# A change to a kernel

A Trainium2 kernel in raw Bass. Each change is traced through the code before it is run; then its result is given, and at the end why.

## The inputs

The reference program's inputs, by name, type and shape:

~~~text
x: float32 [32, 32, 128]
ctx_1024: float32 [32, 257, 128]
L0_xattn_wq: float32 [128, 128]
L0_xattn_bq: float32 [128]
L0_xattn_wk: float32 [128, 128]
L0_xattn_bk: float32 [128]
L0_xattn_wv: float32 [128, 128]
L0_xattn_bv: float32 [128]
L0_xattn_wo: float32 [128, 128]
L0_xattn_bo: float32 [128]
L0_attn_WA: float32 [128, 128]
L0_attn_WB: float32 [128, 128]
L0_attn_WAf: float32 [128, 128]
L0_attn_WBf: float32 [128, 128]
L0_attn_w1: float32 [1, 128]
L0_attn_w2: float32 [1, 128]
L0_attn_b: float32 [1]
L0_attn_Wc: float32 [1, 128]
L0_ffn_gate_kernel: float32 [128, 8]
L0_ffn_w0: float32 [8, 128, 512]
L0_ffn_w1: float32 [8, 128, 512]
L0_ffn_wo: float32 [8, 512, 128]
~~~

## The kernel

This version passes the check below. Parts that the changes do not touch are left out, as marked.

~~~python
from contextlib import ExitStack
import concourse.bass as bass
from concourse import mybir
F32 = mybir.dt.float32
F32R = mybir.dt.float32r
BF16 = mybir.dt.bfloat16
F16 = mybir.dt.float16
I32 = mybir.dt.int32
U32 = mybir.dt.uint32
ALU = mybir.AluOpType
ACT = mybir.ActivationFunctionType
AX = mybir.AxisListType
B, SQ, D = 32, 32, 128
SKV = 257
KEYS = 256
H, HD = 16, 8
G, J = 4, 4
TOK = B * SQ
NT = TOK // 128
BPT = 128 // SQ
E, F, FC = 8, 512, 4
HALF = TOK // 2
HT = NT // 2
TOPK = 2
SLOT_TILES = (TOPK * TOK + E * 127) // 128
SLOT_BUFS = 6
Y_BUFS = 4
LATE = 2
STORED = SLOT_TILES - LATE
TABLE_ROWS = TOPK * TOK
ROW = D + 2
EPS = 1e-5
Q_SCALE = float(HD) ** -0.5
W_Q, W_K, W_V, W_O, W_B, W_BF = (slice(n * D, (n + 1) * D) for n in range(6))
V_BQ, V_BK, V_BV, V_W1, V_W2, V_B = (slice(n, n + 1) for n in range(6))
KV_BUFS, CTX_BUFS = 4, 3
GROUPS = ((0, 3), (3, 6), (6, 8))
HEAD_GROUPS = ((0, 1), (1, 4), (4, 6), (6, 8))
LATE_TILES = (4, 8)
def build(nc, x, ctx_keys, ctx_last, weights, mix_back, vectors, rows, gate, w01, wo, out):
    with ExitStack() as stack:
        def sb(name, shape, dt=F32):
            return stack.enter_context(nc.sbuf_tensor(name, shape, dt))
        def sem(name):
            return stack.enter_context(nc.semaphore(name))
        x_tok = sb("x_tok", [128, NT, D])
        x1_tok = sb("x1_tok", [128, NT, D])
        x2_tok = sb("x2_tok", [128, NT, D])
        w_sb = sb("w_sb", [128, 6 * D])
        vec_sb = sb("vec_sb", [128, 6])
# ... lines 51 to 73 left out
        ctx_sb = [sb(f"ctx_sb{n}", [128, BPT, KEYS]) for n in range(CTX_BUFS)]
# ... lines 75 to 101 left out
        before = sb("before", [128, 128], BF16)
# ... lines 103 to 119 left out
        at_slot = sb("at_slot", [128, TOPK * NT, 128], F16)
        slot_row = sb("slot_row", [128, SLOT_TILES], U32)
        tile_after = sb("tile_after", [1, SLOT_TILES, E])
        tile_expert_f = sb("tile_expert_f", [1, SLOT_TILES])
        tile_expert = sb("tile_expert", [1, SLOT_TILES], I32)
        rows_tok = sb("rows_tok", [128, NT, TOPK, ROW])
        empty_row = sb("empty_row", [128, ROW])
        w01_sb = sb("w01_sb", [128, E, 2, F])
        wo_sb = sb("wo_sb", [128, E, FC, D])
        table_loader = sb("table_loader", [128, 1])
        slot_sb = [sb(f"slot_sb{n}", [128, ROW]) for n in range(SLOT_BUFS)]
        slot_meta = sb("slot_meta", [128, SLOT_TILES, 2])
        slot_ft = [sb(f"slot_ft{n}", [128, 128]) for n in range(2)]
        silu_sb = [sb(f"silu_sb{n}", [128, F]) for n in range(2)]
        w01_now = [sb(f"w01_now{n}", [128, 2, F]) for n in range(2)]
        hid_ft = [sb(f"hid_ft{n}", [128, FC, 128]) for n in range(2)]
        y_sb = [sb(f"y_sb{n}", [128, D]) for n in range(Y_BUFS)]
        y_row = [sb(f"y_row{n}", [128, 1], U32) for n in range(Y_BUFS)]
        planes_sb = [pt_sb[c][:].rearrange("p t (n d) -> p (t n) d", d=D) for c in range(TOPK)]
        token_no = sb("token_no", [128, NT, 128])
        late_token = [sb(f"late_token{n}", [128, 1]) for n in range(LATE)]
        late_at = [sb(f"late_at{n}", [128, NT, 128]) for n in range(LATE)]
        out_sb = norm_tok
        zero_rows = sb("zero_rows", [128, D])
        planes = nc.dram_tensor("planes", (TOPK * TOK, D), F32).ap()
        table = nc.dram_tensor("table", (TABLE_ROWS + 1, ROW), F32).ap()
        bank = [stack.enter_context(nc.psum_tensor(f"bank{n}", [128, 512], F32)) for n in range(8)]
        s_bank = bank[0:4]
# ... lines 148 to 154 left out
        expert_in, table_stored = sem("expert_in"), sem("table_stored")
        slot_in = [sem(f"slot_in{n}") for n in range(SLOT_BUFS)]
        y_stored = [sem(f"y_stored{n}") for n in range(Y_BUFS)]
        plane_in = [sem(f"plane_in{n}") for n in range(2 * TOPK)]
        planes_added, sum_ready, out_done = sem("planes_added"), sem("sum_ready"), sem("out_done")
# ... lines 160 to 165 left out
        masks_ready, scales_ready, scale_rows_ready, spread_done, spread_read, att_ready = (
            sem(n) for n in ("masks_ready", "scales_ready", "scale_rows_ready", "spread_done", "spread_read", "att_ready"))
        slot_turned, slot_ft_ready, gate_half_done, up_half_done, silu_ready, hid_ready = (
            sem(n) for n in ("slot_turned", "slot_ft_ready", "gate_half_done", "up_half_done",
                             "silu_ready", "hid_ready"))
        meta_kept = sem("meta_kept")
        token_no_ready, zero_ready, planes_cleared, late_at_ready, late_spread = (
            sem(n) for n in ("token_no_ready", "zero_ready", "planes_cleared", "late_at_ready", "late_spread"))
        gate_w_ready, up_w_ready, y_done, y_ready = (
            sem(n) for n in ("gate_w_ready", "up_w_ready", "y_done", "y_ready"))
# ... lines 176 to 198 left out
        block = stack.enter_context(nc.Block())
        def tile(t):
            return slice(t * 128, (t + 1) * 128)
        def half(n):
            return slice(n * HALF, (n + 1) * HALF)
        def half_tiles(n):
            return slice(n * HT, (n + 1) * HT)
        def group(g):
            return range(*GROUPS[g])
        def group_tiles(g):
            return slice(*GROUPS[g])
        def group_tokens(g):
            return slice(128 * GROUPS[g][0], 128 * GROUPS[g][1])
        def group_batches(g):
            return slice(BPT * GROUPS[g][0], BPT * GROUPS[g][1])
        def group_columns(g):
            return slice(0, 128 * len(group(g)))
        wo_bank, mixed_bank = (bank[6], bank[3], bank[2]), (bank[5], bank[6], bank[7])
        turn1_bank, turn2_bank = (bank[0], bank[1], bank[4]), (bank[3], bank[0], bank[1])
        logits_bank = (bank[2], bank[3], bank[4])
        def z_batches(g):
            return z_ft[:, group_tokens(g)].rearrange("p (b q) -> p b q", q=SQ)
        def mixed(g, t):
            return mixed_bank[g][:, (D + 1) * t:(D + 1) * (t + 1)]
        def y_stores(s):
            return 16 * (s // Y_BUFS + 1)
        def late_step(b):
            i = LATE_TILES[0] + (b - 1) // 2
            if b < 1 or i >= LATE_TILES[1]:
                return None, None
            return ("turn", "queries")[(b - 1) % 2], i
        def slot_loads(s):
            return 16 * (s // SLOT_BUFS + 1)
        @block.sync
        def _(sp):
            sp.dma_start(x_tok[:, 0, :], x[tile(0), :]).then_inc(x_in[0], 16)
            sp.dma_start(vec_sb[:], vectors).then_inc(vec_in, 16)
            sp.dma_start(x_tok[:, 1:NT, :], x[128:TOK, :].rearrange("(t p) d -> p t d", p=128)).then_inc(x_in[1], 16)
            sp.dma_start(ctx_sb[0][:, 1:BPT, :], ctx_keys[:, 1:BPT, :]).then_inc(ctx_in[0], 16)
            for i in range(1, CTX_BUFS):
                sp.dma_start(ctx_sb[i][:], ctx_keys[:, BPT * i:BPT * (i + 1), :]).then_inc(ctx_in[i], 16)
            sp.dma_start(row_sb[:], rows.partition_broadcast(128)).then_inc(row_in, 16)
            sp.dma_start(gate_sb[:], gate).then_inc(gate_in, 16)
            sp.dma_start(mix_back_sb[:], mix_back).then_inc(mix_in, 16)
            sp.wait_ge(empty_ready, 1)
            sp.dma_start(table[TABLE_ROWS:TABLE_ROWS + 1, :], empty_row[0:1, :]).then_inc(table_stored, 16)
            sp.wait_ge(zero_ready, 1)
            sp.dma_start(w01_sb[:, 0, :, :], w01[0]).then_inc(expert_in, 16)
            sp.dma_start(wo_sb[:, 0, :, :], wo[0]).then_inc(expert_in, 16)
            for i in range(1, B // BPT):
                if i >= CTX_BUFS:
                    sp.wait_ge(kv_done, BPT * (i - CTX_BUFS + 1))
                    sp.dma_start(ctx_sb[i % CTX_BUFS][:], ctx_keys[:, BPT * i:BPT * (i + 1), :]
                                 ).then_inc(ctx_in[i % CTX_BUFS], 16)
                sp.dma_start(w01_sb[:, i, :, :], w01[i]).then_inc(expert_in, 16)
                sp.dma_start(wo_sb[:, i, :, :], wo[i]).then_inc(expert_in, 16)
            for c in range(TOPK):
                sp.dma_start(planes[TOK * c:TOK * (c + 1), :].rearrange("(p t) d -> p t d", t=NT),
                             zero_rows[:].unsqueeze(1).to_broadcast([128, NT, D])).then_inc(planes_cleared, 16)
            for g in range(len(GROUPS)):
                for c in range(TOPK):
                    if c == 1:
                        sp.wait_ge(twin_ready, g + 1)
                    sp.wait_ge(top_w_ready, TOPK * g + c + 1)
                    tokens = group_tokens(g)
                    sp.dma_start(table[TOK * c + tokens.start:TOK * c + tokens.stop, :].rearrange("(t p) r -> p t r", p=128),
                                 rows_tok[:, group_tiles(g), c, :]).then_inc(table_stored, 16)
            for s in range(STORED - Y_BUFS, STORED):
                sp.wait_ge(y_stored[s % Y_BUFS], y_stores(s))
            for n in range(2):
                for c in range(TOPK):
                    sp.dma_start(planes_sb[c][:, half_tiles(n), :],
                                 planes[TOK * c:TOK * (c + 1), :].rearrange("(p t) d -> p t d", t=NT)[:, half_tiles(n), :]
                                 ).then_inc(plane_in[TOPK * n + c], 16)
            for n in range(2):
                sp.wait_ge(sum_ready, n + 1)
                sp.dma_start(out[half(n), :].rearrange("(t p) d -> p t d", p=128), out_sb[:, half_tiles(n), :]
                             ).then_inc(out_done, 16)
            sp.wait_ge(out_done, 16 * 2)
        @block.gpsimd
        def _(pool):
            steps = [0]
            def own(ins):
                steps[0] += 1
                ins.then_inc(pool_step, 1)
                pool.wait_ge(pool_step, steps[0])
# ... lines 285 to 301 left out
            def late_normalise(i):
                pool.tensor_scalar(norm_tok[:, i, :], x_tok[:, i, :], mean_var[:, i, 0:1], rstd[:, i:i + 1],
                                   ALU.subtract, ALU.mult).then_inc(late_normed, 1)
# ... lines 305 to 356 left out
            def residual(i):
                pool.wait_ge(row_in, 16)
                pool.wait_ge(x_in[min(i, 1)], 16)
                pool.tensor_tensor(x1_tok[:, i, :], x_tok[:, i, :], row_sb[:, 0, :], ALU.add).then_inc(xbo_ready, 1)
            def last_key(b):
                if b >= KV_BUFS:
                    pool.wait_ge(scores_done, G * (b - KV_BUFS + 1))
                pool.tensor_copy(kv_sb[b % KV_BUFS][:, 0, KEYS:SKV], k_last[:, b:b + 1]).then_inc(k_last_ready, 1)
# ... lines 365 to 376 left out
            def keep_last(b):
                pool.wait_ge(probs_ready, G * (b + 1))
                pool.tensor_copy(sum_last[:, 1, b, :], p_sb[b % 2][:, :, KEYS]).then_inc(last_kept, 1)
            def add_heads(b):
                pool.wait_ge(o_masked_ready, b + 1)
                m, h = o_masked[b % 2], o_half[b % 2]
                pool.tensor_tensor(h[:], m[:, 0:2, :], m[:, 2:4, :], ALU.add).then_inc(o_half_ready, 1)
                pool.wait_ge(o_half_ready, b + 1)
                pool.tensor_tensor(o_ft[:, SQ * b:SQ * (b + 1)], h[:, 0, :], h[:, 1, :], ALU.add).then_inc(o_added, 1)
# ... lines 386 to 399 left out
            for b in range(B + 2):
# ... lines 401 to 408 left out
                if b >= 2:
                    add_heads(b - 2)
                if b % BPT == 1 and BPT < b < B:
                    spread_scales(b // BPT - 1)
                if b in (0, 3):
                    head_inverse_roots(2 + b // 3)
                if b < 2 * (NT - LATE_TILES[0]) and b % 2 == 0:
                    late_normalise(LATE_TILES[0] + b // 2)
                if b % BPT == 2 and 2 <= b // BPT < 5:
                    mix_constants(b // BPT - 2)
                if b % BPT in (0, 3) and 2 <= b // BPT < 6:
                    residual(2 * (b // BPT - 2) + b % BPT // 3)
            inverse_roots(1)
# ... lines 422 to 428 left out
            for g in range(len(GROUPS)):
                t = group_tiles(g)
                pool.wait_ge(normed[g], 2)
                pool.tensor_copy(rows_tok[:, t, 1, 0:D], rows_tok[:, t, 0, 0:D]).then_inc(twin_ready, 1)
            def gather(s):
                pool.indirect_dma_start(slot_sb[s % SLOT_BUFS][:], None, table,
                                        bass.IndirectOffsetOnAxis(slot_row[:, s:s + 1], 0)
                                        ).then_inc(slot_in[s % SLOT_BUFS], 16)
            pool.wait_ge(in_tile_ready, 1)
            ne = [128, TOPK, NT, SLOT_TILES]
            pool.tensor_tensor(row_in_tile[:].rearrange("p (c t) s -> p c t s", c=TOPK), in_tile[:],
                               row_back[:].unsqueeze(3).to_broadcast(ne), ALU.mult).then_inc(row_in_tile_ready, 1)
            pool.wait_ge(table_stored, 16 * (TOPK * len(GROUPS) + 1))
            pool.wait_ge(slot_row_ready, 1)
            for s in range(SLOT_BUFS):
                gather(s)
            last_row = pool.to_reg(TOPK * TOK - 1)
            pool.wait_ge(planes_cleared, 16 * TOPK)
            for s in range(STORED):
                pool.wait_ge(y_ready, s + 1)
                pool.indirect_dma_start(
                    planes, bass.IndirectOffsetOnAxis(y_row[s % Y_BUFS][:], 0), y_sb[s % Y_BUFS][:], None,
                    bounds_check=last_row, oob_is_err=False).then_inc(y_stored[s % Y_BUFS], 16)
                if s + SLOT_BUFS < SLOT_TILES:
                    pool.wait_ge(slot_turned, s + 1)
                    pool.wait_ge(meta_kept, s + 1)
                    gather(s + SLOT_BUFS)
            for n in range(2):
                t = half_tiles(n)
                for c in range(TOPK):
                    pool.wait_ge(plane_in[TOPK * n + c], 16)
                pool.tensor_tensor(planes_sb[1][:, t, :], planes_sb[0][:, t, :], planes_sb[1][:, t, :], ALU.add
                                   ).then_inc(planes_added, 1)
        @block.scalar
        def _(act):
            def normalise(nth, g, src, dst):
                act.wait_ge(shift_ready, 2 * (nth - 1) + g + 1)
                for t in group(g):
                    last = act.activation(dst[:, t, :], src[:, t, :], ACT.Identity, scale=rstd[:, t:t + 1],
                                          bias=shift[:, t:t + 1])
                last.then_inc(normed[g], 1)
            def shifted_features(g):
                act.wait_ge(norm_turned[g], 1)
                act.wait_ge(mix_ready, 4)
                u = turn1_bank[g][:, group_columns(g)].rearrange("p (b q) -> p b q", q=SQ)
                act.activation(z_batches(g)[:, :, 1:SQ], u[:, :, 1:SQ], ACT.Copy).then_inc(z_ready[g], 1)
                act.activation(end_ft[:, group_batches(g), SQ - 1:SQ], u[:, :, SQ - 1:SQ], ACT.Copy)
                act.activation(first_ft[:, group_batches(g), 0:1], u[:, :, 0:1], ACT.Copy).then_inc(edges_ready[g], 1)
            def gates(g):
                act.wait_ge(mixed_done, g + 1)
                columns = mixed_bank[g][:, 0:(D + 1) * len(group(g))].rearrange("p (t c) -> p t c", c=D + 1)[:, :, D]
                act.activation(gamma[:, group_tiles(g)], columns, ACT.Sigmoid, bias=vec_sb[:, V_B]).then_inc(gamma_ready, 1)
            def features(g):
                act.wait_ge(norm_turned[g], 2)
                act.activation(norm_ft[:, group_tokens(g)], turn2_bank[g][:, group_columns(g)], ACT.Copy
                               ).then_inc(norm_ft_ready[g], 1)
            act.dma_start(w_sb[:], weights).then_inc(w_in, 16)
            act.dma_start(last_sb[:], ctx_last).then_inc(last_in, 16)
            act.dma_start(ctx_sb[0][:, 0, :], ctx_keys[:, 0, :]).then_inc(ctx_first_in, 16)
            act.wait_ge(pool_step, 1)
            act.activation(table_loader[:], minus_half[:, 0:1], ACT.Exp)
            def head_normalise(n):
                act.wait_ge(head_shift, n + 1)
                for t in range(*HEAD_GROUPS[n]):
                    last = act.activation(norm_tok[:, t, :], x_tok[:, t, :], ACT.Identity, scale=rstd[:, t:t + 1],
                                          bias=shift[:, t:t + 1])
                last.then_inc(head_normed[n], 1)
            def head_features(n, src):
                act.wait_ge(head_turned, n + 1)
                t = slice(128 * HEAD_GROUPS[n][0], 128 * HEAD_GROUPS[n][1])
                act.activation(norm_ft[:, t], src, ACT.Copy).then_inc(head_ft_ready, 1)
            head_normalise(0)
            head_features(0, pt_bank[0][:, 0:128])
            act.wait_ge(vec_in, 16)
            act.wait_ge(kl_done, 1)
            act.activation(k_last[:], s_bank[0][:, 0:B], ACT.Identity, bias=vec_sb[:, V_BK])
            act.activation(v_last[:], s_bank[0][:, B:2 * B], ACT.Copy).then_inc(kl_ready, 1)
            def softmax(b):
                if b >= 2:
# ... lines 508 to 513 left out
            def turned(b):
                for t in range(2):
                    act.wait_ge(pt_done, 2 * b + t + 1)
                    if b >= 2:
                        act.wait_ge(pv_done, b - 1)
                    act.activation(pt_sb[b % 2][:, t, :], pt_bank[t][:], ACT.Copy).then_inc((pt0_ready, pt1_ready)[t], 1)
            head_normalise(1)
            for b in range(B + 1):
# ... lines 522 to 527 left out
            act.activation(table_loader[:], minus_half[:, 0:1], ACT.Sigmoid)
            normalise(1, 0, x1_tok, norm_tok)
            shifted_features(0)
            normalise(1, 1, x1_tok, norm_tok)
            shifted_features(1)
            gates(0)
            gates(1)
            normalise(2, 0, x2_tok, rows_tok[:, :, 0, 0:D])
            gates(2)
            features(0)
            normalise(2, 1, x2_tok, rows_tok[:, :, 0, 0:D])
            features(1)
            for g in range(len(GROUPS)):
                act.wait_ge(top_ready, g + 1)
                for c in range(TOPK):
                    act.activation(rows_tok[:, group_tiles(g), c, D], top_d[:, group_tiles(g)], ACT.Sigmoid,
                                   scale=1.0 - 2.0 * c).then_inc(top_w_ready, 1)
            act.activation(table_loader[:], minus_half[:, 0:1], ACT.Silu)
            def slot_features(s):
                act.wait_ge(slot_turned, s + 1)
                if s >= 2:
                    act.wait_ge(up_half_done, s - 1)
                act.activation(slot_ft[s % 2][:], bank[7][:, 0:128], ACT.Copy).then_inc(slot_ft_ready, 1)
            def gate_weights(s):
                expert = act.value_load(tile_expert[0:1, s:s + 1], min_val=0, max_val=E - 1)
                if s >= 2:
                    act.wait_ge(gate_half_done, s - 1)
                act.activation(w01_now[s % 2][:, 0, :], w01_sb[:, bass.ds(expert, 1), 0, :].rearrange("p e f -> p (e f)"),
                               ACT.Copy).then_inc(gate_w_ready, 1)
            act.wait_ge(expert_in, 32 * E)
            act.wait_ge(tile_expert_ready, 1)
            gate_weights(0)
            slot_features(0)
            for s in range(SLOT_TILES):
                if s + 1 < SLOT_TILES:
                    slot_features(s + 1)
                act.wait_ge(gate_half_done, s + 1)
                if s >= 2:
                    act.wait_ge(hid_ready, s - 1)
                act.activation(silu_sb[s % 2][:], bank[s % 2][:], ACT.Silu).then_inc(silu_ready, 1)
                if s + 1 < SLOT_TILES:
                    gate_weights(s + 1)
        @block.tensor
        def _(pe):
            def keep_clock_up(products, free_bank):
                for _ in range(products):
                    pe.matmul(free_bank[:], ident[:], w_sb[:, 0:512], start=True, stop=True)
            def turn(nth, g, src, dst):
                pe.wait_ge(normed[g], nth)
                for n, t in enumerate(group(g)):
                    last = pe.transpose(dst[:, tile(n)], src[:, t, :], ident[:])
                last.then_inc(norm_turned[g], 1)
            def keep_warm(products):
                for _ in range(products):
                    pe.matmul(bank[3][:, 0:128], ident[:], ident[:], start=True, stop=True)
            def head_turn(n, dst):
                pe.wait_ge(head_normed[n], 1)
                first = HEAD_GROUPS[n][0]
                for t in range(*HEAD_GROUPS[n]):
                    last = pe.transpose(dst[:, tile(t - first)], norm_tok[:, t, :], ident[:])
                last.then_inc(head_turned, 1)
            def head_queries(n, dst):
                pe.wait_ge(head_ft_ready, n + 1)
                t = slice(128 * HEAD_GROUPS[n][0], 128 * HEAD_GROUPS[n][1])
                pe.matmul(dst, w_sb[:, W_Q], norm_ft[:, t], start=True, stop=True).then_inc(head_q_done, 1)
            def keys_values(b):
# ... lines 594 to 596 left out
                if b == 0:
                    pe.wait_ge(ctx_first_in, 16)
                else:
                    pe.wait_ge(ctx_in[i % CTX_BUFS], 16 * (i // CTX_BUFS + 1))
                ctx = ctx_sb[i % CTX_BUFS]
                pe.matmul(kv_bank[:, 0:KEYS], w_sb[:, W_K], ctx[:, k, :], start=True, stop=True)
                for t in range(2):
                    last = pe.matmul(kv_bank[:, KEYS + 128 * t:KEYS + 128 * (t + 1)], ctx[:, k, tile(t)],
                                     w_sb[:, W_V], start=True, stop=True)
                last.then_inc(kv_done, 1)
# ... lines 607 to 659 left out
            def output_product(g):
                pe.wait_ge(att_ready, GROUPS[g][1])
                for n, t in enumerate(group(g)):
                    last = pe.matmul(wo_bank[g][:, tile(n)], att_ft[:, tile(t)], w_sb[:, W_O], start=True, stop=True)
                last.then_inc(wo_done, 1)
            def mix_vectors():
                pe.wait_ge(mix_in, 16)
                pe.matmul(bank[6][:, 384:385], mix_back_sb[:, 0, :], vec_sb[:, V_W1], start=True, stop=True)
                pe.matmul(bank[6][:, 385:386], mix_back_sb[:, 1, :], vec_sb[:, V_W2], start=True, stop=True
                          ).then_inc(vectors_done, 1)
            def mix(g, tiles):
                for t in tiles:
                    i = GROUPS[g][0] + t
                    b = slice(BPT * i, BPT * (i + 1))
                    if t == 0:
                        pe.wait_ge(z_ready[g], 1)
                    for m in range(2):
                        pe.matmul(mixed(g, t), z_ft[:, 128 * i + m:128 * (i + 1) + m], mix_sb[:, m, :],
                                  start=(m == 0), stop=False)
                    if t == 0:
                        pe.wait_ge(edges_ready[g], 1)
                    pe.matmul(mixed(g, t)[:, D:D + 1], first_ft[:, b, :].rearrange("p b q -> p (b q)"), vec_sb[:, V_W1],
                              start=False, stop=False, skip_group_check=True)
                    last = pe.matmul(mixed(g, t), end_ft[:, b, :].rearrange("p b q -> p (b q)"), end_sb[:],
                                     start=False, stop=True)
                if i == GROUPS[g][1] - 1:
                    last.then_inc(mixed_done, 1)
            def logits(g):
                pe.wait_ge(norm_ft_ready[g], 1)
                for n, t in enumerate(group(g)):
                    last = pe.matmul(logits_bank[g][:, E * n:E * (n + 1)], norm_ft[:, tile(t)], gate_sb[:],
                                     start=True, stop=True)
                last.then_inc(logits_done, 1)
# ... lines 693 to 706 left out
            for b in range(B):
# ... lines 708 to 716 left out
                if b >= 1:
                    weigh_values(b - 1)
                else:
                    head_queries(1, o_bank[:, 0:384])
            output_product(1)
            weigh_values(B - 1)
            pe.wait_ge(o_masked_ready, B)
            spread(NT - 1)
            output_product(2)
            keep_clock_up(1, bank[5])
            turn(1, 0, norm_tok, turn1_bank[0])
            pe.wait_ge(mix_ready, 5)
            mix(0, range(0, 2))
            turn(1, 2, norm_tok, turn1_bank[2])
            turn(1, 1, norm_tok, turn1_bank[1])
            mix(0, range(2, 3))
            mix(1, range(3))
            mix(2, range(2))
            pe.wait_ge(gate_in, 16)
            rows = rows_tok[:, :, 0, 0:D]
            turn(2, 0, rows, turn2_bank[0])
            keep_clock_up(1, bank[4])
            logits(0)
            keep_clock_up(1, bank[4])
            turn(2, 1, rows, turn2_bank[1])
            turn(2, 2, rows, turn2_bank[2])
            logits(1)
            logits(2)
# ... lines 745 to 764 left out
            for n in range(2):
                pe.matmul(bank[(4, 6)[n]][:], ident[:], x2_tok[:, half_tiles(n), :].rearrange("p t d -> p (t d)"),
                          start=True, stop=False, skip_group_check=True)
            def turn_slots(s):
                pe.wait_ge(slot_in[s % SLOT_BUFS], slot_loads(s))
                if s >= 1:
                    pe.wait_ge(slot_ft_ready, s)
                pe.transpose(bank[7][:, 0:128], slot_sb[s % SLOT_BUFS][:, 0:D], ident[:]).then_inc(slot_turned, 1)
            def half_hidden(s, m):
                if m == 0:
                    pe.wait_ge(slot_ft_ready, s + 1)
                pe.wait_ge((gate_w_ready, up_w_ready)[m], s + 1)
                if s >= 2:
                    pe.wait_ge((silu_ready, hid_ready)[m], s - 1)
                for c in range(FC):
                    last = pe.matmul(bank[2 * m + s % 2][:, tile(c)], w01_now[s % 2][:, m, tile(c)], slot_ft[s % 2][:],
                                     start=True, stop=True)
                last.then_inc((gate_half_done, up_half_done)[m], 1)
            def project(s):
                pe.wait_ge(hid_ready, s + 1)
                if s >= 1:
                    pe.wait_ge(y_ready, s)
                for c in range(FC):
                    last = pe.matmul(bank[5][:, 0:D], hid_ft[s % 2][:, c, :],
                                     wo_sb[:, bass.ds(expert[s], 1), c, :].rearrange("p e d -> p (e d)"),
                                     start=(c == 0), stop=(c == FC - 1))
                last.then_inc(y_done, 1)
            def spread_late(s):
                pe.wait_ge(late_at_ready, s - STORED + 1)
                pe.wait_ge(y_ready, s + 1)
                for n in range(2):
                    for t in range(HT):
                        last = pe.matmul(bank[(4, 6)[n]][:, tile(t)], late_at[s - STORED][:, HT * n + t, :],
                                         y_sb[s % Y_BUFS][:], start=False, stop=(s == SLOT_TILES - 1), skip_group_check=True)
                    last.then_inc(late_spread, 1)
            pe.wait_ge(tile_expert_ready, 1)
            pe.wait_ge(expert_in, 32 * E)
            expert = {}
            def load_expert(s):
                expert[s] = pe.value_load(tile_expert[0:1, s:s + 1], min_val=0, max_val=E - 1)
            load_expert(0)
            turn_slots(0)
            for s in range(SLOT_TILES):
                half_hidden(s, 0)
                if s + 1 < SLOT_TILES:
                    load_expert(s + 1)
                if s + 1 < SLOT_TILES:
                    turn_slots(s + 1)
                half_hidden(s, 1)
                if s >= 1:
                    project(s - 1)
                if s > STORED:
                    spread_late(s - 1)
            project(SLOT_TILES - 1)
            spread_late(SLOT_TILES - 1)
        @block.vector
        def _(dve):
            steps = [0]
            def own(ins):
                steps[0] += 1
                ins.then_inc(dve_step, 1)
                dve.wait_ge(dve_step, steps[0])
            def row_sums(g, src):
                for t in group(g):
                    last = dve.bn_stats(stats[:, t, :], src[:, t, :])
                steps[0] += 1
                last.then_inc(dve_step, 1)
            def variances(g):
                dve.wait_ge(dve_step, steps[0])
                for t in group(g):
                    last = dve.bn_aggr(mean_var[:, t, :], stats[:, t, :])
                own(last)
                t = group_tiles(g)
                if g < len(GROUPS) - 1:
                    dve.tensor_scalar(minus_mean[:, t], mean_var[:, t, 0], -1.0, None, ALU.mult)
                dve.tensor_scalar(var_eps[:, t], mean_var[:, t, 1], EPS, None, ALU.add).then_inc(var_ready, 1)
            def normalise(nth, src, dst):
                dve.wait_ge(rstd_ready, nth)
                for t in group(2):
                    last = dve.tensor_scalar(dst[:, t, :], src[:, t, :], mean_var[:, t, 0:1],
                                             rstd[:, t:t + 1], ALU.subtract, ALU.mult)
                last.then_inc(normed[2], 1)
            def shifted_features(g):
                dve.wait_ge(norm_turned[g], 1)
                dve.wait_ge(mix_ready, 4)
                u = turn1_bank[g][:, group_columns(g)].rearrange("p (b q) -> p b q", q=SQ)
                dve.tensor_copy(z_batches(g)[:, :, 1:SQ], u[:, :, 1:SQ]).then_inc(z_ready[g], 1)
                dve.tensor_copy(end_ft[:, group_batches(g), SQ - 1:SQ], u[:, :, SQ - 1:SQ])
                dve.tensor_copy(first_ft[:, group_batches(g), 0:1], u[:, :, 0:1]).then_inc(edges_ready[g], 1)
            def features(g):
                dve.wait_ge(norm_turned[g], 2)
                dve.tensor_copy(norm_ft[:, group_tokens(g)], turn2_bank[g][:, group_columns(g)]).then_inc(norm_ft_ready[g], 1)
            def head_statistics(n):
# ... lines 858 to 866 left out
                if n < 2:
                    dve.tensor_scalar(minus_mean[:, t], mean_var[:, t, 0], -1.0, None, ALU.mult)
                dve.tensor_scalar(var_eps[:, t], mean_var[:, t, 1], EPS, None, ALU.add).then_inc(head_var, 1)
            def first_queries(batches):
                dve.wait_ge(vec_in, 16)
# ... lines 872 to 879 left out
            def head_query_rows():
                dve.wait_ge(head_q_done, 2)
                dve.tensor_scalar(q_ft[:, 128:512], o_bank[:, 0:384], vec_sb[:, V_BQ], Q_SCALE, ALU.add, ALU.mult
                                  ).then_inc(head_q_ready, 1)
            own(dve.memset(kv_bias[:], 0.0))
            dve.wait_ge(vec_in, 16)
            dve.tensor_scalar(kv_bias[:, 0, :], kv_bias[:, 0, :], vec_sb[:, V_BK], None, ALU.add).then_inc(kv_bias_ready, 1)
            head_statistics(0)
            head_statistics(1)
# ... lines 889 to 894 left out
            dve.wait_ge(masks_ready, 2)
            dve.tensor_scalar(scaled_mask[:], head_mask[:], Q_SCALE, None, ALU.mult).then_inc(masks_ready, 1)
            first_queries(range(3))
            def maxima(b, finished=None):
                for g in range(G):
                    dve.wait_ge(scores_done, G * b + g + 1)
# ... lines 901 to 906 left out
            def keys_values(b):
                dve.wait_ge(kv_done, b + 1)
                if b >= KV_BUFS:
                    dve.wait_ge(pv_done, b - KV_BUFS + 1)
                dve.tensor_tensor(kv_sb[b % KV_BUFS][:, :, 0:KEYS], kv_bank[:].rearrange("p (s k) -> p s k", s=2), kv_bias[:],
                                  ALU.add).then_inc(kv_ready, 1)
            def take_output(b):
# ... lines 914 to 919 left out
                if step == "turn":
                    dve.tensor_copy(norm_ft[:, tile(i)], o_bank[:, 384:512]).then_inc(late_ft_ready, 1)
                elif step == "queries":
                    dve.tensor_scalar(q_ft[:, tile(i)], o_bank[:, 384:512], vec_sb[:, V_BQ], Q_SCALE, ALU.add, ALU.mult
# ... lines 924 to 935 left out
            def scale_last(i):
                dve.wait_ge(spread_done, i + 1)
                dve.wait_ge(kl_ready, 1)
                shape = [128, BPT, SQ]
                dve.tensor_tensor(last_part[:].rearrange("p (k q) -> p k q", q=SQ),
                                  o_bank[:, 256:384].rearrange("p (k q) -> p k q", q=SQ),
                                  v_last[:, BPT * i:BPT * (i + 1)].unsqueeze(2).to_broadcast(shape), ALU.mult)
            def scale_keys(i):
                dve.wait_ge(o_added, BPT * (i + 1))
                dve.tensor_tensor(keys_part[:], o_bank[:, 128:256], o_ft[:, tile(i)], ALU.mult).then_inc(spread_read, 1)
            def finish_tile(i):
                dve.wait_ge(spread_read, i + 1)
                dve.scalar_tensor_tensor(out=att_ft[:, tile(i)], in0=last_part[:], scalar=vec_sb[:, V_BV],
                                         in1=keys_part[:], op0=ALU.add, op1=ALU.add).then_inc(att_ready, 1)
            def spread_last():
                dve.wait_ge(scales_ready, NT)
                dve.wait_ge(spread_done, NT - 1)
                shape = [128, BPT * G, SQ]
                dve.tensor_tensor(scale_rows[:, 1, :, :, :].rearrange("p k g q -> p (k g) q"),
                                  scales[:, 1, :].unsqueeze(2).to_broadcast(shape),
                                  query_ident[:].unsqueeze(1).to_broadcast(shape), ALU.mult).then_inc(last_rows_ready, 1)
            def add_residual(g):
                dve.wait_ge(xbo_ready, GROUPS[g][1])
                dve.wait_ge(wo_done, g + 1)
                part = x1_tok[:, group_tiles(g), :].rearrange("p t d -> p (t d)")
                own(dve.tensor_tensor(part, wo_bank[g][:, group_columns(g)], part, ALU.add))
            def mixed_rows(g):
                dve.wait_ge(gamma_ready, g + 1)
                dve.wait_ge(u_x1_ready, g + 1)
                for n, t in enumerate(group(g)):
                    last = dve.scalar_tensor_tensor(out=x2_tok[:, t, :], in0=mixed(g, n)[:, 0:D], scalar=gamma[:, t:t + 1],
                                                    in1=u_x1[:, t, :], op0=ALU.mult, op1=ALU.add)
                last.then_inc(x2_ready, 1)
                dve.wait_ge(x2_ready, g + 1)
# ... lines 970 to 972 left out
            for b in range(B + 2):
# ... lines 974 to 984 left out
                if b == B:
                    add_residual(0)
                    dve.wait_ge(vectors_done, 1)
                    dve.tensor_copy(mix_sb[:, :, D], bank[6][:, 384:386]).then_inc(mix_ready, 1)
                if b >= BPT and b % BPT == 0:
                    scale_tile(b // BPT - 1)
                if b == B:
# ... lines 992 to 1005 left out
            variances(2)
            normalise(1, x1_tok, norm_tok)
            shifted_features(2)
            def logits(g):
                return logits_bank[g][:, 0:len(group(g)) * E].rearrange("p (t e) -> p t e", e=E)
            def best(g):
                dve.wait_ge(logits_done, g + 1)
                for n, t in enumerate(group(g)):
                    last = dve.max(top[:, t, :], logits(g)[:, n, :])
                own(last)
                dve.tensor_tensor(top_d[:, group_tiles(g)], top[:, group_tiles(g), 0], top[:, group_tiles(g), 1],
                                  ALU.subtract).then_inc(top_ready, 1)
            def best_at(g):
                for n, t in enumerate(group(g)):
                    last = dve.max_index(top_at[:, t, :], top[:, t, :], logits(g)[:, n, :])
                return last
            for g in range(len(GROUPS)):
                mixed_rows(g)
                row_sums(g, x2_tok)
                variances(g)
            best(0)
            normalise(2, x2_tok, rows_tok[:, :, 0, 0:D])
            best_at(0)
            features(2)
            best(1)
            best(2)
            best_at(1)
            own(best_at(2))
            dve.wait_ge(consts_ready, 10)
            te = [128, NT, E]
            for c in range(TOPK):
                last = dve.tensor_tensor(pick[:, c, :, :], expert_no[:].unsqueeze(1).to_broadcast(te),
                                         top_at[:, :, c:c + 1].to_broadcast(te), ALU.is_equal)
            own(last)
            dve.tensor_tensor(chosen[:], pick[:, 0, :, :], pick[:, 1, :, :], ALU.add).then_inc(chosen_ready, 1)
            ee = [128, E, E]
            dve.wait_ge(ranks_done, 1)
            own(dve.tensor_tensor(square[:], bank[7][:, 128:128 + E].unsqueeze(2).to_broadcast(ee),
                                  tile_starts[:].unsqueeze(1).to_broadcast(ee), ALU.is_gt))
# ... lines 1045 to 1055 left out
            own(dve.tensor_copy(slot_at[:], slot_of[:]))
            dve.tensor_scalar(slot_tile[:], slot_at[:], 7, None, ALU.logical_shift_right)
            own(dve.tensor_scalar(slot_in_tile[:], slot_at[:], 127, None, ALU.bitwise_and))
            ne = [128, TOPK, NT, SLOT_TILES]
            dve.tensor_tensor(in_tile[:], slot_tile[:].unsqueeze(3).to_broadcast(ne),
                              tile_no[:].unsqueeze(1).unsqueeze(1).to_broadcast(ne), ALU.is_equal).then_inc(in_tile_ready, 1)
            for c in range(TOPK):
                for t in range(NT):
                    last = dve.tensor_scalar(at_slot[:, NT * c + t, :], slot_nos[:], slot_in_tile[:, c, t:t + 1], None,
                                             ALU.is_equal)
                last.then_inc(at_slot_ready, 1)
# ... lines 1067 to 1069 left out
            se = [1, SLOT_TILES, E]
            own(dve.tensor_tensor(end_tile[:], first_tile[:], n_tiles[:], ALU.add))
            own(dve.tensor_tensor(tile_after[:], tile_no[0:1, 0:SLOT_TILES].unsqueeze(2).to_broadcast(se),
                                  end_tile[0:1, :].unsqueeze(1).to_broadcast(se), ALU.is_ge))
            own(dve.tensor_reduce(tile_expert_f[:], tile_after[:], AX.X, ALU.add))
            dve.tensor_scalar(tile_expert[:], tile_expert_f[:], float(E - 1), None, ALU.min
                              ).then_inc(tile_expert_ready, 1)
            def keep_meta(s):
                dve.wait_ge(slot_in[s % SLOT_BUFS], slot_loads(s))
                dve.tensor_copy(slot_meta[:, s, :], slot_sb[s % SLOT_BUFS][:, D:ROW]).then_inc(meta_kept, 1)
            def up_weights(s):
                expert = dve.value_load(tile_expert[0:1, s:s + 1], min_val=0, max_val=E - 1)
                if s >= 2:
                    dve.wait_ge(up_half_done, s - 1)
                dve.tensor_copy(w01_now[s % 2][:, 1, :], w01_sb[:, bass.ds(expert, 1), 1, :].rearrange("p e f -> p (e f)")
                                ).then_inc(up_w_ready, 1)
            def place_late(s):
                n = s - STORED
                dve.wait_ge(meta_kept, s + 1)
                own(dve.tensor_scalar(late_token[n][:], slot_meta[:, s, 1:2], float(TOK), -float(TOK), ALU.is_ge, ALU.mult))
                own(dve.tensor_tensor(late_token[n][:], late_token[n][:], slot_meta[:, s, 1:2], ALU.add))
                dve.wait_ge(token_no_ready, 1)
                dve.tensor_scalar(late_at[n][:], token_no[:], late_token[n][:], None, ALU.is_equal).then_inc(late_at_ready, 1)
            def weigh_output(s):
                dve.wait_ge(y_done, s + 1)
                dve.wait_ge(meta_kept, s + 1)
                if s >= Y_BUFS:
                    dve.wait_ge(y_stored[s % Y_BUFS], y_stores(s - Y_BUFS))
                if s < STORED:
                    dve.tensor_copy(y_row[s % Y_BUFS][:], slot_meta[:, s, 1:2])
                dve.tensor_scalar(y_sb[s % Y_BUFS][:], bank[5][:, 0:D], slot_meta[:, s, 0:1], None,
                                  ALU.mult).then_inc(y_ready, 1)
            dve.wait_ge(expert_in, 32 * E)
            dve.wait_ge(tile_expert_ready, 1)
            up_weights(0)
            keep_meta(0)
            for s in range(SLOT_TILES):
                if s + 1 < SLOT_TILES:
                    keep_meta(s + 1)
                    up_weights(s + 1)
                dve.wait_ge(silu_ready, s + 1)
                dve.wait_ge(up_half_done, s + 1)
                if s >= 2:
                    dve.wait_ge(y_done, s - 1)
                dve.tensor_tensor(hid_ft[s % 2][:].rearrange("p c r -> p (c r)"), silu_sb[s % 2][:], bank[2 + s % 2][:],
                                  ALU.mult).then_inc(hid_ready, 1)
                if s >= 1:
                    weigh_output(s - 1)
                if STORED <= s + 1 < SLOT_TILES:
                    place_late(s + 1)
            weigh_output(SLOT_TILES - 1)
            for n in range(2):
                dve.wait_ge(late_spread, 2 * (LATE - 1) + n + 1)
                dve.wait_ge(planes_added, n + 1)
                dve.tensor_tensor(out_sb[:, half_tiles(n), :].rearrange("p t d -> p (t d)"), bank[(4, 6)[n]][:],
                                  planes_sb[1][:, half_tiles(n), :].rearrange("p t d -> p (t d)"), ALU.add
                                  ).then_inc(sum_ready, 1)
def kernel(**inputs):
    import numpy as np
    import concourse.bacc as bacc
# ... lines 1130 to 1132 left out
    arrays = {
# ... lines 1134 to 1143 left out
        "w01": np.stack([a["L0_ffn_w0"], a["L0_ffn_w1"]], axis=2),
        "wo": a["L0_ffn_wo"].reshape(E, FC, 128, D).transpose(0, 2, 1, 3),
    }
    arrays = {name: np.ascontiguousarray(value) for name, value in arrays.items()}
    nc = bacc.Bacc("TRN2", target_bir_lowering=False, num_devices=1)
    args = [nc.dram_tensor(name, v.shape, mybir.dt.from_np(v.dtype), kind="ExternalInput").ap()
            for name, v in arrays.items()]
    out = nc.dram_tensor("out", (TOK, D), F32, kind="ExternalOutput").ap()
    build(nc, *args, out)
    result = run_bass_kernel_spmd(nc, [arrays], core_ids=[0])
    return result.results[0]["out"].reshape(B, SQ, D)
~~~

## The check

Each version is built for the chip and then run in the instruction-level simulator with its race detector on. The run must end, and the outputs must be finite and agree with the reference within bounds. A version can fail by a data race, a semaphore race, a deadlock, NaN or inf, wrong values, a read of memory that it has not written, or a refusal by the build. The simulator fills memory that was never written with NaN and refuses most reads of bytes that still belong to an earlier tile.

## Change 1, to the kernel above

~~~diff
--- before.py
+++ after.py
@@ -24,6 +24,7 @@
 TOPK = 2
 SLOT_TILES = (TOPK * TOK + E * 127) // 128
 SLOT_BUFS = 6
+AHEAD = 3
 Y_BUFS = 4
 LATE = 2
 STORED = SLOT_TILES - LATE
@@ -129,10 +130,10 @@
         table_loader = sb("table_loader", [128, 1])
         slot_sb = [sb(f"slot_sb{n}", [128, ROW]) for n in range(SLOT_BUFS)]
         slot_meta = sb("slot_meta", [128, SLOT_TILES, 2])
-        slot_ft = [sb(f"slot_ft{n}", [128, 128]) for n in range(2)]
+        slot_ft = [sb(f"slot_ft{n}", [128, 128]) for n in range(AHEAD)]
         silu_sb = [sb(f"silu_sb{n}", [128, F]) for n in range(2)]
-        w01_now = [sb(f"w01_now{n}", [128, 2, F]) for n in range(2)]
-        hid_ft = [sb(f"hid_ft{n}", [128, FC, 128]) for n in range(2)]
+        w01_now = [ctx_sb[n][:].rearrange("p b k -> p (b k)").rearrange("p (m f) -> p m f", f=F) for n in range(AHEAD)]
+        hid_ft = [sb(f"hid_ft{n}", [128, FC, 128]) for n in range(AHEAD)]
         y_sb = [sb(f"y_sb{n}", [128, D]) for n in range(Y_BUFS)]
         y_row = [sb(f"y_row{n}", [128, 1], U32) for n in range(Y_BUFS)]
         planes_sb = [pt_sb[c][:].rearrange("p t (n d) -> p (t n) d", d=D) for c in range(TOPK)]
@@ -227,6 +228,12 @@
             if b < 1 or i >= LATE_TILES[1]:
                 return None, None
             return ("turn", "queries")[(b - 1) % 2], i
+        def outputs(s):
+            if s < 2:
+                return range(0)
+            return range(s - 2, s - 1) if s < STORED else range(STORED - 2, STORED) if s == STORED else range(s - 1, s)
+        def y_part(s):
+            return bank[(5, 3)[s % 2]][:, 0:D]
         def slot_loads(s):
             return 16 * (s // SLOT_BUFS + 1)
         @block.sync
@@ -444,15 +451,19 @@
                 gather(s)
             last_row = pool.to_reg(TOPK * TOK - 1)
             pool.wait_ge(planes_cleared, 16 * TOPK)
+            for s in range(2):
+                pool.wait_ge(slot_turned, s + 1)
+                pool.wait_ge(meta_kept, s + 1)
+                gather(s + SLOT_BUFS)
             for s in range(STORED):
+                if s + 2 + SLOT_BUFS < SLOT_TILES:
+                    pool.wait_ge(slot_turned, s + 3)
+                    pool.wait_ge(meta_kept, s + 3)
+                    gather(s + 2 + SLOT_BUFS)
                 pool.wait_ge(y_ready, s + 1)
                 pool.indirect_dma_start(
                     planes, bass.IndirectOffsetOnAxis(y_row[s % Y_BUFS][:], 0), y_sb[s % Y_BUFS][:], None,
                     bounds_check=last_row, oob_is_err=False).then_inc(y_stored[s % Y_BUFS], 16)
-                if s + SLOT_BUFS < SLOT_TILES:
-                    pool.wait_ge(slot_turned, s + 1)
-                    pool.wait_ge(meta_kept, s + 1)
-                    gather(s + SLOT_BUFS)
             for n in range(2):
                 t = half_tiles(n)
                 for c in range(TOPK):
@@ -545,28 +556,29 @@
             act.activation(table_loader[:], minus_half[:, 0:1], ACT.Silu)
             def slot_features(s):
                 act.wait_ge(slot_turned, s + 1)
-                if s >= 2:
-                    act.wait_ge(up_half_done, s - 1)
-                act.activation(slot_ft[s % 2][:], bank[7][:, 0:128], ACT.Copy).then_inc(slot_ft_ready, 1)
+                if s >= AHEAD:
+                    act.wait_ge(up_half_done, s - AHEAD + 1)
+                act.activation(slot_ft[s % AHEAD][:], bank[7][:, 0:128], ACT.Copy).then_inc(slot_ft_ready, 1)
             def gate_weights(s):
                 expert = act.value_load(tile_expert[0:1, s:s + 1], min_val=0, max_val=E - 1)
-                if s >= 2:
-                    act.wait_ge(gate_half_done, s - 1)
-                act.activation(w01_now[s % 2][:, 0, :], w01_sb[:, bass.ds(expert, 1), 0, :].rearrange("p e f -> p (e f)"),
+                if s >= AHEAD:
+                    act.wait_ge(gate_half_done, s - AHEAD + 1)
+                act.activation(w01_now[s % AHEAD][:, 0, :], w01_sb[:, bass.ds(expert, 1), 0, :].rearrange("p e f -> p (e f)"),
                                ACT.Copy).then_inc(gate_w_ready, 1)
             act.wait_ge(expert_in, 32 * E)
             act.wait_ge(tile_expert_ready, 1)
             gate_weights(0)
             slot_features(0)
+            gate_weights(1)
+            slot_features(1)
             for s in range(SLOT_TILES):
-                if s + 1 < SLOT_TILES:
-                    slot_features(s + 1)
                 act.wait_ge(gate_half_done, s + 1)
                 if s >= 2:
                     act.wait_ge(hid_ready, s - 1)
                 act.activation(silu_sb[s % 2][:], bank[s % 2][:], ACT.Silu).then_inc(silu_ready, 1)
-                if s + 1 < SLOT_TILES:
-                    gate_weights(s + 1)
+                if s + 2 < SLOT_TILES:
+                    slot_features(s + 2)
+                    gate_weights(s + 2)
         @block.tensor
         def _(pe):
             def keep_clock_up(products, free_bank):
@@ -728,8 +740,8 @@
             pe.wait_ge(mix_ready, 5)
             mix(0, range(0, 2))
             turn(1, 2, norm_tok, turn1_bank[2])
+            mix(0, range(2, 3))
             turn(1, 1, norm_tok, turn1_bank[1])
-            mix(0, range(2, 3))
             mix(1, range(3))
             mix(2, range(2))
             pe.wait_ge(gate_in, 16)
@@ -774,18 +786,20 @@
                 if m == 0:
                     pe.wait_ge(slot_ft_ready, s + 1)
                 pe.wait_ge((gate_w_ready, up_w_ready)[m], s + 1)
-                if s >= 2:
-                    pe.wait_ge((silu_ready, hid_ready)[m], s - 1)
+                if m == 0 and s >= 2:
+                    pe.wait_ge(silu_ready, s - 1)
+                if m == 1 and s >= 1:
+                    pe.wait_ge(hid_ready, s)
                 for c in range(FC):
-                    last = pe.matmul(bank[2 * m + s % 2][:, tile(c)], w01_now[s % 2][:, m, tile(c)], slot_ft[s % 2][:],
+                    last = pe.matmul(bank[(s % 2, 2)[m]][:, tile(c)], w01_now[s % AHEAD][:, m, tile(c)], slot_ft[s % AHEAD][:],
                                      start=True, stop=True)
                 last.then_inc((gate_half_done, up_half_done)[m], 1)
             def project(s):
                 pe.wait_ge(hid_ready, s + 1)
-                if s >= 1:
-                    pe.wait_ge(y_ready, s)
+                if s >= 2:
+                    pe.wait_ge(y_ready, s - 1)
                 for c in range(FC):
-                    last = pe.matmul(bank[5][:, 0:D], hid_ft[s % 2][:, c, :],
+                    last = pe.matmul(y_part(s), hid_ft[s % AHEAD][:, c, :],
                                      wo_sb[:, bass.ds(expert[s], 1), c, :].rearrange("p e d -> p (e d)"),
                                      start=(c == 0), stop=(c == FC - 1))
                 last.then_inc(y_done, 1)
@@ -804,19 +818,19 @@
                 expert[s] = pe.value_load(tile_expert[0:1, s:s + 1], min_val=0, max_val=E - 1)
             load_expert(0)
             turn_slots(0)
+            turn_slots(1)
             for s in range(SLOT_TILES):
                 half_hidden(s, 0)
                 if s + 1 < SLOT_TILES:
                     load_expert(s + 1)
-                if s + 1 < SLOT_TILES:
-                    turn_slots(s + 1)
+                if s + 2 < SLOT_TILES:
+                    turn_slots(s + 2)
                 half_hidden(s, 1)
-                if s >= 1:
-                    project(s - 1)
-                if s > STORED:
-                    spread_late(s - 1)
+                for done in outputs(s):
+                    project(done)
             project(SLOT_TILES - 1)
-            spread_late(SLOT_TILES - 1)
+            for s in range(STORED, SLOT_TILES):
+                spread_late(s)
         @block.vector
         def _(dve):
             steps = [0]
@@ -1023,13 +1037,13 @@
                 mixed_rows(g)
                 row_sums(g, x2_tok)
                 variances(g)
+            normalise(2, x2_tok, rows_tok[:, :, 0, 0:D])
             best(0)
-            normalise(2, x2_tok, rows_tok[:, :, 0, 0:D])
             best_at(0)
             features(2)
             best(1)
+            best_at(1)
             best(2)
-            best_at(1)
             own(best_at(2))
             dve.wait_ge(consts_ready, 10)
             te = [128, NT, E]
@@ -1079,9 +1093,9 @@
                 dve.tensor_copy(slot_meta[:, s, :], slot_sb[s % SLOT_BUFS][:, D:ROW]).then_inc(meta_kept, 1)
             def up_weights(s):
                 expert = dve.value_load(tile_expert[0:1, s:s + 1], min_val=0, max_val=E - 1)
-                if s >= 2:
-                    dve.wait_ge(up_half_done, s - 1)
-                dve.tensor_copy(w01_now[s % 2][:, 1, :], w01_sb[:, bass.ds(expert, 1), 1, :].rearrange("p e f -> p (e f)")
+                if s >= AHEAD:
+                    dve.wait_ge(up_half_done, s - AHEAD + 1)
+                dve.tensor_copy(w01_now[s % AHEAD][:, 1, :], w01_sb[:, bass.ds(expert, 1), 1, :].rearrange("p e f -> p (e f)")
                                 ).then_inc(up_w_ready, 1)
             def place_late(s):
                 n = s - STORED
@@ -1097,24 +1111,26 @@
                     dve.wait_ge(y_stored[s % Y_BUFS], y_stores(s - Y_BUFS))
                 if s < STORED:
                     dve.tensor_copy(y_row[s % Y_BUFS][:], slot_meta[:, s, 1:2])
-                dve.tensor_scalar(y_sb[s % Y_BUFS][:], bank[5][:, 0:D], slot_meta[:, s, 0:1], None,
+                dve.tensor_scalar(y_sb[s % Y_BUFS][:], y_part(s), slot_meta[:, s, 0:1], None,
                                   ALU.mult).then_inc(y_ready, 1)
             dve.wait_ge(expert_in, 32 * E)
             dve.wait_ge(tile_expert_ready, 1)
             up_weights(0)
             keep_meta(0)
+            up_weights(1)
+            keep_meta(1)
             for s in range(SLOT_TILES):
-                if s + 1 < SLOT_TILES:
-                    keep_meta(s + 1)
-                    up_weights(s + 1)
                 dve.wait_ge(silu_ready, s + 1)
                 dve.wait_ge(up_half_done, s + 1)
-                if s >= 2:
-                    dve.wait_ge(y_done, s - 1)
-                dve.tensor_tensor(hid_ft[s % 2][:].rearrange("p c r -> p (c r)"), silu_sb[s % 2][:], bank[2 + s % 2][:],
+                if s >= AHEAD:
+                    dve.wait_ge(y_done, s - AHEAD + 1)
+                dve.tensor_tensor(hid_ft[s % AHEAD][:].rearrange("p c r -> p (c r)"), silu_sb[s % 2][:], bank[2][:],
                                   ALU.mult).then_inc(hid_ready, 1)
-                if s >= 1:
-                    weigh_output(s - 1)
+                if s + 2 < SLOT_TILES:
+                    keep_meta(s + 2)
+                    up_weights(s + 2)
+                for done in outputs(s):
+                    weigh_output(done)
                 if STORED <= s + 1 < SLOT_TILES:
                     place_late(s + 1)
             weigh_output(SLOT_TILES - 1)
~~~

### Trace

**Step 1. The hunks.**
- `AHEAD = 3` is new. With `(2048 + 1016) // 128`, `SLOT_TILES` is 23 and `STORED` is 21.
- `slot_ft` and `hid_ft` grow to 3 buffers; `w01_now` becomes three views of `ctx_sb[0..2]`.
- `outputs(s)` is new; `y_part(s)` is bank 5 for even s and bank 3 for odd s.
- Pool: gathers 6 and 7 precede the loop; inside it, gather(s+8) precedes scatter s.
- Scalar: `slot_features` and `gate_weights` run two tiles ahead, with waits modulo 3.
- Tensor: the third tile of `mix(0)` moves before `turn(1, 1)`; the up half always uses bank 2; turns run two ahead; `project` follows `outputs`; both `spread_late` calls move to the end.
- Vector: `normalise(2)` precedes `best(0)`, `best_at(1)` precedes `best(2)`; the slot loop prefetches two ahead and delays `weigh_output`.

**Step 2. Who still owns `ctx_sb` at the first `w01_now` write?** One buffer is [128, 4, 256], which is 1024 fp32 per partition; `(m f)` with f=512 gives [128, 2, 512]. Three indices match `CTX_BUFS = 3`. The view follows the `ctx_sb` line.
The readers printed are the matmuls of `keys_values`, ending in `last.then_inc(kv_done, 1)`. The Vector engine does `dve.wait_ge(kv_done, b + 1)` through b=31 and later raises `tile_expert_ready`. ACT's `gate_weights(0)` comes after `act.wait_ge(tile_expert_ready, 1)`, and `up_weights(0)` is on the Vector engine itself. Each context DMA landed before a PE wait on `ctx_in` or `ctx_first_in`. The old contents are dead. A further alias in lines 75 to 101 or 103 to 119 cannot be judged.
The space need falls: three buffers move out of 8 KiB of dedicated storage, against 2.5 KiB added.

**Step 3. Reuse of `w01_now` and `slot_ft`.** Scalar iteration 0 fills index 2, fresh, with no wait. Iteration 1 writes tile 3 into index 0: `up_half_done >= 1` for `slot_ft` and `gate_half_done >= 1` for the gate plane. Tile 0's gate half precedes its up half on the PE, so one count covers both reads of `slot_ft[0]`. Iteration 20 writes tile 22 into index 1, waiting for 20, which is tile 19, the former tenant. `up_weights` has the same counts for its plane, with `up_half_done`. Each line `s - AHEAD + 1` names exactly the tile three back.

**Step 4. Does the two-ahead transpose block itself in bank 7?** `turn_slots(1)` waits for `slot_ft_ready >= 1`. ACT raises that in `slot_features(0)`, before the loop, needing only `slot_turned >= 1`. In PE iteration 10, `turn_slots(12)` waits for 12, raised by `slot_features(11)` in ACT iteration 9. That one waits for `slot_turned >= 12` (PE iteration 9) and `up_half_done >= 9`. In iteration 20, tile 22 is turned after 22 copies. Writer and reader of bank 7 alternate, and nothing waits on a later iteration.

**Step 5. Up half in a single bank.** `half_hidden(s, 1)` for s>=1 waits for `hid_ready >= s`, so the Vector product of tile s-1 has read `bank[2]` before it is overwritten. The gate bank waits for `silu_ready >= s - 1`, which is the read of tile s-2 in the same parity. `silu_sb[s % 2]` is rewritten after `hid_ready >= s - 1`. Is there a cycle? Vector iteration s-1 raises hid after silu and up of tile s-1 and `y_done >= s - 3`; the last is project(s-4), issued in PE iteration s-2. The chain runs backwards only.

**Step 6. Outputs by hand.** `outputs` is empty for 0 and 1, gives 0 at s=2, 8 at s=10, 18 at s=20, 19 and 20 at s=21, 21 at s=22; tile 22 follows the loop. All 23 occur once, in order, on both engines.
PE s=21: project(19) and project(20) need `hid_ready` 20 and 21, the latter already required by the up half, and `y_ready` 18 and 19; `weigh_output(18)` is in Vector iteration 20. PE s=22: project(21) needs hid 22 and `y_ready >= 20`, raised in Vector iteration 21. Project(22) needs hid 23 and `y_ready >= 21`.
For hid of tile 22, `y_done >= 20` comes from project(19) in PE iteration 21. No deadlock appears.

**Step 7. Is bank 3 clear for odd outputs?** `project(1)` runs in PE iteration 3. Bank 3 earlier held `logits_bank[1]`, read by `best(1)` and `best_at(1)`, all before `tile_expert_ready`, for which the PE waits. Afterwards `project(s)` waits for `y_ready >= s - 1`, meaning tile s-2 of the same parity has been weighed. The PE writing one bank while the Vector engine reads the other does not collide, by the PSUM page of the Trainium skill, which names collisions per bank and quadrant. That page also limits a `first_mm` clear to its own bank, so the open sums in banks 4 and 6 survive.

**Step 8. `hid_ft` and `expert`.** hid(3) overwrites index 0 after `y_done >= 1`; hid(22) overwrites index 1 after 20 (tile 19). `expert[19]` to `expert[22]` can be live together; `load_expert(s+1)` always precedes its use.

**Step 9. Gathers against scatters.** The printed gathers are 0-5, then 6 and 7, then s+8 for s=0..14, which is 8..22. Gather(6) waits for turn and meta counts of 1, both met before either loop. In loop trip s, the waits for s+3 release the tenant s+2 of slot `(s+2) % 6`. Trip 14 loads tile 22 over tile 16 after counts of 17.
Does meta wait on a stalled scatter? Vector iteration 10 keeps tile 12, gathered in pool trip 4, behind scatter 3, needing `y_ready >= 4`, from Vector iteration 5. Both PE and Vector have passed a slot's previous `slot_in` value before the next increment is issued, so the waits stay unambiguous.
`weigh_output(4)` waits for `y_stored[0] >= 16`, scatter 0, issued after `y_ready` 1 from Vector iteration 2. Tiles 21 and 22 use buffers 1 and 2 after stores 17 and 18.

**Step 10. Late tiles.** `place_late(21)` is in Vector iteration 20, with `meta_kept >= 22`; tile 21 was kept in iteration 19. `spread_late(21)` at the end reads `y_sb[1]`; tile 22 uses `y_sb[2]`, so no overwrite occurs. `late_spread` reaches 2 then 4; the final waits of 3 and 4 match the second pass over banks 4 and 6.

**Step 11. The mix reorder.** `mix(0, range(2, 3))` reads `z_ft` columns 256..384. Could column 384 race with group 1? `z_batches(1)[:, :, 1:SQ]` begins at 385, so no. Its `z_ready[0]` and `edges_ready[0]` waits were made in the first part. It writes bank 5, and `turn(1, 1)` writes bank 1 behind its own `normed[1]` wait. `mixed_done` still rises once for group 0, first in order.

**Step 12. The Vector reorder.** `normalise(2)` needs `rstd_ready >= 2`, pool work fed by the earlier `variances`; part of `inverse_roots` is left out. Nothing printed makes it need `best(0)`. It raises `normed[2]` earlier, which only releases `turn(2, 2)`. `best_at(1)` reads `top` after `best(1)`'s `own(last)` wait, so the stale same-engine read the skill's VectorE page measured is closed. The final `own(best_at(2))` still follows every index write on a FIFO queue.

**Step 13. Weighing.** No fault was found. The riskiest access is `w01_now` over `ctx_sb`, closed by the `kv_done` waits ahead of `tile_expert_ready`; next is bank 2, closed by `pe.wait_ge(hid_ready, s)`. The remaining doubt lies in unseen aliases of `ctx_sb`. The forecast is a pass.

Verdict before the run: it passes the check (chance of passing: 86 in 100).

### Result

The version passed the check. It also gave the right result on a Trainium2 chip.

## Why change 1 passed

A near version failed with a data race:

~~~text
PsumBankConflict: PSUM bank conflict (core 0): DVE READ(bank5) and the earlier PE WRITE(bank5) both use PSUM bank 5, partitions 0-31, and nothing orders them: the earlier instruction is PE instruction #943 and engine DVE is only synchronized with PE instructions through #932.
Prior Instruction I-3379 :  PE Matmult out=[dt.float32@bank5_set+128:[[512, 128], [1, 128]]] in=[dt.float32@wo_sb_set:R[PE_tmp_3377][[4096, 128], [1, 128]], dt.float32@hid_ft1_set+128:[[512, 128], [1, 128]]] start_tensor_calc=False stop_tensor_calc=False tile_size=(128, 128) tile_position=(0, 0) 
[cut]
~~~

From that version to this one:

~~~diff
--- before.py
+++ after.py
@@ -234,5 +234,5 @@
             return range(s - 2, s - 1) if s < STORED else range(STORED - 2, STORED) if s == STORED else range(s - 1, s)
         def y_part(s):
-            return bank[5][:, D * (s % 2):D * (s % 2 + 1)]
+            return bank[(5, 3)[s % 2]][:, 0:D]
         def slot_loads(s):
             return 16 * (s // SLOT_BUFS + 1)
@@ -787,8 +787,10 @@
                     pe.wait_ge(slot_ft_ready, s + 1)
                 pe.wait_ge((gate_w_ready, up_w_ready)[m], s + 1)
-                if s >= 2:
-                    pe.wait_ge((silu_ready, hid_ready)[m], s - 1)
+                if m == 0 and s >= 2:
+                    pe.wait_ge(silu_ready, s - 1)
+                if m == 1 and s >= 1:
+                    pe.wait_ge(hid_ready, s)
                 for c in range(FC):
-                    last = pe.matmul(bank[2 * m + s % 2][:, tile(c)], w01_now[s % AHEAD][:, m, tile(c)], slot_ft[s % AHEAD][:],
+                    last = pe.matmul(bank[(s % 2, 2)[m]][:, tile(c)], w01_now[s % AHEAD][:, m, tile(c)], slot_ft[s % AHEAD][:],
                                      start=True, stop=True)
                 last.then_inc((gate_half_done, up_half_done)[m], 1)
@@ -1123,5 +1125,5 @@
                 if s >= AHEAD:
                     dve.wait_ge(y_done, s - AHEAD + 1)
-                dve.tensor_tensor(hid_ft[s % AHEAD][:].rearrange("p c r -> p (c r)"), silu_sb[s % 2][:], bank[2 + s % 2][:],
+                dve.tensor_tensor(hid_ft[s % AHEAD][:].rearrange("p c r -> p (c r)"), silu_sb[s % 2][:], bank[2][:],
                                   ALU.mult).then_inc(hid_ready, 1)
                 if s + 2 < SLOT_TILES:
~~~

The riskiest place is the output product running one tile ahead of its evacuation. Beside `hid_ready`, `project(s)` waits only for `pe.wait_ge(y_ready, s - 1)`, which shows tile s-2 weighed. Tile s-1 may still be under the Vector read in `weigh_output`, so the two tiles need different banks. `bank[(5, 3)[s % 2]][:, 0:D]` gives them that, and the wait covers the previous tile of the same parity.

The near version put both parities in bank 5, in columns `D * (s % 2)` onward. The message shows a PE write at `bank5_set+128` from `hid_ft1_set`, an odd tile, unordered with a Vector read of bank 5, partitions 0-31. The read is likely `weigh_output` of the even tile before it; the message does not print that instruction. Disjoint columns do not help. The PSUM page of the Trainium skill states the deciding rule: two engines must be kept apart by bank and quadrant, not by address. The message enforces it.

Bank 3 was free only because the up halves left it: all use `bank[2]`, guarded by `pe.wait_ge(hid_ready, s)`, after the Vector product of tile s-1. In the kernel before the change, `pe.wait_ge(y_ready, s)` protected the single bank 5.

The trace in hindsight. The forecast was right. Step 7 decided it: `y_ready >= s - 1` covers only the same parity, and separate banks make that enough. Step 5 closed the price, bank 2 under `hid_ready >= s`. Step 1 is false at "both `spread_late` calls move to the end": only the call for tile 21 moves; that for tile 22 already followed the loop. Step 2 is false at "three buffers move out": two `w01_now` buffers of 4 KiB had dedicated storage; the 8 KiB total is right. Step 12 is false at "which only releases `turn(2, 2)`": the pool also waits with `pool.wait_ge(normed[g], 2)` before its copy into `rows_tok[:, t, 1, 0:D]`, so that copy may start earlier too; it still follows the rows it reads. The other recounted values hold. Steps 2 and 12 left open aliases of `ctx_sb` in left-out lines and parts of `inverse_roots`; the pass shows no fault from either in the simulated run, and the chip result was right too.

To carry over. When a wait on a PSUM consumer is loosened by one tile, check that the tiles now live together sit in different banks, not merely different columns. If a bank is taken over for this from a user that must then go on with fewer banks, check that this former user has a stricter wait.
